# A change to a kernel

A Trainium2 kernel in Tile for eight cores. Each change is traced through the code before it is run; then its result is given, and at the end why.

## The kernel

This version passes the check below.

~~~python
from contextlib import ExitStack
import ml_dtypes
import numpy as np
import concourse.bass as bass
from concourse import mybir
F32 = mybir.dt.float32
BF = mybir.dt.bfloat16
I32 = mybir.dt.int32
ACT = mybir.ActivationFunctionType
ALU = mybir.AluOpType
AX = mybir.AxisListType
PSUM = bass.MemoryType.PSUM
ET = mybir.EngineType
EPS = 1e-5
RANKS = ("core_a", "core_b", "hbm")
SCALE = float(1.0 / np.sqrt(8.0))
SAFE = 40.0
def input_shard_spec():
    rows = (RANKS, None)
    spec = {"L0_attn_x": (RANKS, None, None)}
    for k in ("attn_wq", "attn_wk", "attn_wv", "attn_wo", "attn_w1", "attn_w2", "attn_w3", "ffn_h1_w", "ffn_h2_w", "ffn_w3_w"):
        spec["L0_" + k] = rows
    for k in ("ffn_h1_s", "ffn_h2_s", "ffn_w3_s"):
        spec["L0_" + k] = (RANKS,)
    return spec
def _const_table():
    p = np.arange(128)
    dk = p % 8
    pos = np.arange(512, dtype=np.float64)
    ang = pos[None, :] / np.power(10000.0, 2.0 * (dk // 2) / 8.0)[:, None]
    cos = np.cos(ang)
    sin = np.sin(ang) * np.where(dk % 2 == 0, -1.0, 1.0)[:, None]
    jm = ((p // 8) % 4)[:, None] == np.repeat(np.arange(4), 256)[None, :]
    return np.concatenate([cos, sin, jm], axis=1).astype(np.float32).astype(ml_dtypes.bfloat16)
def kernel(tc, ins, outs):
    nc = tc.nc
    I = {k[3:]: v[tuple(slice(None) for _ in v.shape)] for k, v in ins.items()}
    out = outs[0][:, :, :]
    ctab_d = nc.inline_tensor(_const_table(), name="ctab")
    with tc.tile_pool(name="sb", bufs=1) as sb, tc.tile_pool(name="wk", bufs=3) as wk, tc.tile_pool(
        name="pp", bufs=14
    ) as pp, ExitStack() as stack:
        P = {}
        def psum_phase(i, m):
            stack.close()
            P["m"] = m
            P["ps"] = stack.enter_context(tc.tile_pool(name=f"ps{i}", bufs=2, space=PSUM, reuse_waits="tile"))
        def s_tile(name):
            return P["ps"].tile([128, 2, 512], F32, name=name, tag="s", bufs=2)
        def m_tile(shape, name, dt=F32):
            return P["ps"].tile(shape, dt, name=name, tag="m", bufs=P["m"])
        psum_phase(1, 3)
        xb = sb.tile([128, 4, 128], BF, name="xb")
        def load_x(g, eng):
            eng.dma_start(out=xb[:, 2 * g : 2 * g + 2, :], in_=I["attn_x"][0, 256 * g : 256 * g + 256].rearrange("(t p) d -> p t d", p=128))
        def load_rows(name, key, eng):
            t = sb.tile([128, 4, I[key].shape[1]], BF, name=name)
            eng.dma_start(out=t[:], in_=I[key].rearrange("(p c) d -> p c d", c=4))
            return t
        def load_vec(name, key, c, eng):
            t = sb.tile([I[key].shape[0] // c, c], BF, name=name)
            eng.dma_start(out=t[:], in_=I[key].rearrange("(p c) -> p c", c=c))
            return t
        dum = sb.tile([128, 512], BF, name="dum")
        nc.vector.memset(dum[:], 0.0)
        ident = sb.tile([128, 128], BF, name="ident")
        nc.vector.memset(ident[:], 1.0)
        nc.gpsimd.affine_select(out=ident[:], in_=ident[:], compare_op=ALU.is_equal, fill=0.0, base=0, pattern=[[1, 128]], channel_multiplier=-1)
        neghalf = sb.tile([128, 8], F32, name="neghalf")
        nc.vector.memset(neghalf[:], -0.5)
        vaug = sb.tile([128, 4, 16, 9], BF, name="vaug")
        def load_plain(name, key, eng):
            t = sb.tile(list(I[key].shape), BF, name=name)
            eng.dma_start(out=t[:], in_=I[key])
            return t
        load_x(0, nc.sync)
        fw1 = load_rows("fw1", "ffn_w1_w", nc.scalar)
        s1b = load_vec("s1b", "ffn_w1_s", 4, nc.gpsimd)
        fw2 = load_rows("fw2", "ffn_w2_w", nc.scalar)
        fh1 = load_plain("fh1", "ffn_h1_w", nc.sync)
        t1b = load_vec("t1b", "ffn_h1_s", 1, nc.gpsimd)
        s2b = load_vec("s2b", "ffn_w2_s", 4, nc.gpsimd)
        load_x(1, nc.sync)
        fh2 = load_plain("fh2", "ffn_h2_w", nc.sync)
        t2b = load_vec("t2b", "ffn_h2_s", 1, nc.gpsimd)
        gw1 = load_plain("gw1", "attn_w1", nc.sync)
        gw3 = load_plain("gw3", "attn_w3", nc.sync)
        fw3 = load_plain("fw3", "ffn_w3_w", nc.sync)
        gw2 = load_plain("gw2", "attn_w2", nc.sync)
        aw = sb.tile([16, 4, 128], BF, name="aw")
        for i, k in enumerate(("wq", "wk", "wv", "wo")):
            nc.sync.dma_start(out=aw[:, i, :], in_=I["attn_" + k])
        ctab = sb.tile([128, 2048], BF, name="ctab_sb")
        nc.sync.dma_start(out=ctab[:], in_=ctab_d[:, :])
        cosT = ctab[:, 0:512]
        sinT = ctab[:, 512:1024]
        jmask = ctab[:, 1024:2048].rearrange("p (j q) -> p j q", j=4)
        tiny = sb.tile([128, 2], F32, name="tiny")
        nc.vector.memset(tiny[:], 0.0)
        def preload(fn):
            return nc.scalar.activation(tiny[:, 1:2], tiny[:, 0:1], fn)
        w1T = sb.tile([128, 4, 128], BF, name="w1T")
        w2T = sb.tile([128, 4, 128], BF, name="w2T")
        GW = ((64, 4), (64, 6), (16, 14))
        my = [sb.tile([128, m, n], BF, name=f"my{i}") for i, (m, n) in enumerate(GW)]
        ev = [sb.tile([128, 8, m * n], BF, name=f"ev{i}") for i, (m, n) in enumerate(GW)]
        full = [e[:].rearrange("p r (o c) -> p (r o) c", c=n) for e, (m, n) in zip(ev, GW)]
        def h1T(k, c):
            return full[0][:, 128 * c : 128 * c + 128, k]
        def h2T(k, c):
            return full[1][:, 128 * c : 128 * c + 128, k]
        def g1T(c):
            return full[1][:, 128 * c : 128 * c + 128, 4]
        def g3T(c):
            return full[1][:, 128 * c : 128 * c + 128, 5]
        def w3T(k):
            return full[2][:, :, k]
        def g2T(k):
            return full[2][:, :, 4 + k]
        woT = full[2][:, :, 8]
        awT = [full[2][:, :, 9 + i] for i in range(5)]
        def fw1T(c):
            return w1T[:, c, :]
        def fw2T(c):
            return w2T[:, c, :]
        def dcopy(o, i):
            nc.vector.tensor_copy(o, i)
        def acopy(o, i):
            nc.scalar.copy(o, i)
        def transposes(blocks, name):
            pt = m_tile([128, len(blocks), 128], name, BF)
            for i, b in enumerate(blocks):
                nc.tensor.transpose(pt[:, i, :], in_=b, identity=ident[:])
            return pt
        def stats(src, name):
            T = len(src)
            st = wk.tile([128, T, 6], F32, name="st" + name, tag="st")
            mv = wk.tile([128, T, 2], F32, name="mv" + name, tag="mv")
            for i, s in enumerate(src):
                nc.vector.bn_stats(st[:, i, :], s)
                nc.vector.bn_aggr(mv[:, i, :], st[:, i, :])
            return mv
        def rsqrt(src_ap, n, name):
            r = wk.tile([128, n], F32, name="r" + name, tag="rs")
            nc.gpsimd.tensor_tensor(r[:], src_ap, neghalf[:, 0:n], op=ALU.pow)
            return r
        def to_T(xn, n, dst, evac):
            pt = transposes([xn[:, i, :] for i in range(n)], "ptT")
            evac(dst, pt[:].rearrange("p a b -> p (a b)"))
        def layernorm_T(src, n, name, dst, evac):
            mv = stats(src, name)
            ve = wk.tile([128, n], F32, name="ve" + name, tag="ve")
            nc.vector.tensor_scalar(ve[:], mv[:, :, 1], EPS, None, op0=ALU.add)
            r = rsqrt(ve[:], n, name)
            xn = wk.tile([128, n, 128], BF, name="xn" + name, tag="xn")
            for i in range(n):
                nc.vector.tensor_scalar(xn[:, i, :], src[i], mv[:, i, 0:1], r[:, i : i + 1], op0=ALU.subtract, op1=ALU.mult)
            to_T(xn, n, dst, evac)
        def gate_mm(wa, wb, xT, W, c0, cols, tag, name):
            nch = cols // W
            p = s_tile("pg" + name) if cols == 512 else m_tile([128, 2, cols], "pg" + name)
            for a, w in enumerate((wa, wb)):
                for c in range(nch):
                    nc.tensor.matmul(p[:, a, c * W : c * W + W], lhsT=w(c0 + c), rhs=xT, start=True, stop=True)
            return p
        def flat(ap):
            return ap.rearrange("p c w -> p (c w)")
        def gate_silu(p, dst, W, c0, cols, name):
            sl = wk.tile([128, cols], BF, name="sl" + name, tag="sl")
            nc.scalar.activation(sl[:], p[:, 0, :], ACT.Silu)
            nc.vector.tensor_tensor(flat(dst[:, c0 : c0 + cols // W, :]), p[:, 1, :], sl[:], op=ALU.mult)
        def gate_tanh(p, dst, W, c0, cols, name):
            th = wk.tile([128, cols], F32, name="th" + name, tag="th")
            nc.scalar.activation(th[:], p[:, 0, :], ACT.Tanh, scale=0.5)
            u = wk.tile([128, cols], F32, name="u" + name, tag="u")
            nc.vector.scalar_tensor_tensor(u[:], th[:], 1.0, p[:, 0, :], op0=ALU.add, op1=ALU.mult)
            nc.vector.scalar_tensor_tensor(flat(dst[:, c0 : c0 + cols // W, :]), u[:], 0.5, p[:, 1, :], op0=ALU.mult, op1=ALU.mult)
        def hid_mm(wT, src, W, c0, name):
            p = m_tile([128, 512], "ph" + name)
            for c in range(512 // W):
                for k in range(4):
                    nc.tensor.matmul(p[:, c * W : c * W + W], lhsT=wT(k, c0 + c), rhs=src[:, k, :], start=(k == 0), stop=(k == 3))
            return p
        def hid_act(p, dst, W, c0):
            nc.scalar.activation(flat(dst[:, c0 : c0 + 512 // W, :]), p[:], ACT.Gelu)
        def down(a, wT, n, name):
            p = m_tile([128, n, 128], "pd" + name)
            for t in range(n):
                for k in range(4):
                    nc.tensor.matmul(p[:, t, :], lhsT=a[:, k, t * 128 : t * 128 + 128], rhs=wT(k), start=(k == 0), stop=(k == 3))
            return p
        def ln_stats(src, n, name):
            mv = stats(src, name)
            ve = wk.tile([128, n], F32, name="ve" + name, tag="ve")
            nc.vector.tensor_scalar(ve[:], mv[:, :, 1], EPS, None, op0=ALU.add)
            return mv, rsqrt(ve[:], n, name)
        def ln_apply(src, n, mv, r, name):
            xn = wk.tile([128, n, 128], BF, name="xn" + name, tag="xn")
            for i in range(n):
                nc.vector.tensor_scalar(xn[:, i, :], src[i], mv[:, i, 0:1], r[:, i : i + 1], op0=ALU.subtract, op1=ALU.mult)
            return xn
        x1 = [sb.tile([128, 2, 128], F32, name=f"x1_{g}") for g in range(2)]
        xT = [sb.tile([128, 256], BF, name=f"xT{g}") for g in range(2)]
        h0 = [sb.tile([128, 4, 256], BF, name=f"h0{g}") for g in range(2)]
        a1 = [sb.tile([128, 4, 256], BF, name=f"a1{g}") for g in range(2)]
        a2 = [sb.tile([128, 4, 256], BF, name=f"a2{g}") for g in range(2)]
        zz = [sb.tile([128, 2, 128], F32, name=f"zz{g}") for g in range(2)]
        hT = [sb.tile([128, 256], BF, name=f"hT{g}") for g in range(2)]
        qm = sb.tile([128, 4, 512], BF, name="qm")
        qk = [sb.tile([128, 2, 256], BF, name=f"qk{g}") for g in range(2)]
        mx = sb.tile([128, 2, 2], F32, name="mx")
        cn = sb.tile([128, 4, 16, 8], BF, name="cn")
        cxt, prs, sc, dmp = {}, {}, {}, {}
        def filler(n=1):
            for _ in range(n):
                nc.tensor.matmul(dmp["t"][:], lhsT=dum[:, 0:128], rhs=dum[:], start=True, stop=True)
        class Unit:
            pass
        def unit(tl):
            U = Unit()
            U.n, U.g, U.i0 = len(tl), tl[0] // 2, tl[0] % 2
            U.lo, U.W, U.tl = 128 * U.i0, 128 * U.n, tl
            U.x = [x1[U.g][:, U.i0 + i, :] for i in range(U.n)]
            U.name = f"u{tl[0]}"
            return U
        units = [unit((0,)), unit((1,)), unit((2, 3))]
        def ai_stats(U):
            U.mv = stats(U.x, "b" + U.name)
            U.ve = sb.tile([128, 2, U.n], F32, name="ve2" + U.name)
            nc.vector.tensor_scalar(U.ve[:, 0, :], U.mv[:, :, 1], 1.0 + EPS, EPS * EPS, op0=ALU.mult, op1=ALU.add)
        def ai_pow(U):
            U.r = rsqrt(U.ve[:, 0, :], U.n, "b" + U.name)
        def ai_z(U):
            nc.vector.tensor_scalar(U.ve[:, 1, :], U.mv[:, :, 1], EPS, None, op0=ALU.add)
            rz = rsqrt(U.ve[:, 1, :], U.n, "bz" + U.name)
            yield
            for i in range(U.n):
                nc.vector.tensor_scalar(zz[U.g][:, U.i0 + i, :], U.x[i], U.mv[:, i, 0:1], rz[:, i : i + 1], op0=ALU.subtract, op1=ALU.mult)
            yield
        def ai_T(U):
            hn = ln_apply(U.x, U.n, U.mv, U.r, "hn" + U.name)
            to_T(hn, U.n, hT[U.g][:, U.lo : U.lo + U.W], dcopy)
        def ai_qkv(U):
            h = hT[U.g][:, U.lo : U.lo + U.W]
            U.pa = m_tile([128, 2, U.W], "pqk")
            U.pb = m_tile([128, 2, U.W], "pqks")
            for p, o in ((U.pa, 0), (U.pb, 3)):
                for i in range(2):
                    nc.tensor.matmul(p[:, i, :], lhsT=awT[o + i], rhs=h, start=True, stop=True)
        def ai_v(U, ev_):
            pv = m_tile([128, U.n, 16, 8], "pv")
            for t in range(U.n):
                nc.tensor.matmul(pv[:, t, :, :], lhsT=hT[U.g][:, U.lo + t * 128 : U.lo + t * 128 + 128], rhs=awT[2], start=True, stop=True)
            ev_(vaug[:, U.tl[0] : U.tl[0] + U.n, :, 0:8], pv[:])
        def ai_rope(U):
            w = U.W
            t1 = wk.tile([128, 2, w], BF, name="t1", tag="t1")
            t2 = wk.tile([128, 2, w], BF, name="t2", tag="t2")
            sl = slice(U.tl[0] * 128, U.tl[0] * 128 + w)
            ls = slice(U.lo, U.lo + w)
            nc.vector.tensor_tensor(t1[:], U.pa[:], cosT[:, sl].unsqueeze(1).to_broadcast([128, 2, w]), op=ALU.mult)
            nc.vector.tensor_tensor(t2[:], U.pb[:], sinT[:, sl].unsqueeze(1).to_broadcast([128, 2, w]), op=ALU.mult)
            nc.vector.tensor_tensor(qk[U.g][:, :, ls], t1[:], t2[:], op=ALU.add)
            nc.vector.tensor_tensor(qm[:, :, sl], qk[U.g][:, 0, ls].unsqueeze(1).to_broadcast([128, 4, w]), jmask[:, :, 0:w], op=ALU.mult)
        def ai_max(g):
            nc.vector.tensor_reduce(mx[:, g, :], qk[g][:], axis=AX.X, op=ALU.max, apply_absolute_value=True)
        def scores(qb, gp, kb):
            s = s_tile("sc")
            for gi in range(2):
                r0 = 32 * (2 * gp + gi)
                nc.tensor.matmul(
                    s[:, gi, :],
                    lhsT=qk[kb // 2][r0 : r0 + 32, 1, (kb % 2) * 128 : (kb % 2) * 128 + 128],
                    rhs=qm[r0 : r0 + 32, :, qb * 128 : qb * 128 + 128],
                    start=True,
                    stop=True,
                    tile_position=(r0, 0),
                )
            return s
        def expo(qb, gp, kb, s):
            pr = pp.tile([128, 2, 512], BF, name="pr", tag="pr")
            nc.scalar.activation(pr[:], s[:], ACT.Exp, scale=SCALE)
            if kb == qb:
                v = pr[:].rearrange("p g (n w) -> p (g n) w", w=128)
                nc.gpsimd.affine_select(out=v, in_=v, compare_op=ALU.is_ge, fill=0.0, base=0, pattern=[[0, 8], [1, 128]], channel_multiplier=-1)
            prs[(qb, gp, kb)] = pr
        def av(qb, gp):
            if gp == 0:
                cxt[qb] = P["ps"].tile([128, 16, 9], F32, name="cx", tag="cx", bufs=1)
            for gi in range(2):
                for j in range(4):
                    h = 4 * (2 * gp + gi) + j
                    for kb in range(qb + 1):
                        nc.tensor.matmul(cxt[qb][:, h, :], lhsT=prs[(qb, gp, kb)][:, gi, j * 128 : j * 128 + 128], rhs=vaug[:, kb, h, :], start=(kb == 0), stop=(kb == qb))
        def normalise(qb):
            cx = cxt[qb]
            rc = wk.tile([128, 16, 1], F32, name="rc", tag="rc")
            nc.vector.reciprocal(rc[:], cx[:, :, 8:9])
            nc.vector.tensor_tensor(cn[:, qb], cx[:, :, 0:8], rc[:].to_broadcast([128, 16, 8]), op=ALU.mult)
        class Grp:
            pass
        grp = []
        for gi, tl in enumerate([(0, 1), (2,), (3,)]):
            G = Grp()
            G.tl, G.n, G.W, G.name = tl, len(tl), 128 * len(tl), f"g{gi}"
            for nm, shape, dt in (
                ("y", [128, G.n, 128], F32),
                ("zx", [128, G.n, 128], F32),
                ("x2", [128, G.n, 128], F32),
                ("yT", [128, G.W], BF),
                ("f", [128, 4, G.W], BF),
                ("xT", [128, G.W], BF),
                ("h0", [128, 4, G.W], BF),
                ("a1", [128, 4, G.W], BF),
                ("a2", [128, 4, G.W], BF),
                ("x3", [128, G.n, 128], BF),
                ("every", [128, 8, G.W], BF),
            ):
                setattr(G, nm, sb.tile(shape, dt, name=nm + G.name))
            G.xh = x1[tl[0] // 2][:, tl[0] % 2 : tl[0] % 2 + G.n, :]
            G.zh = zz[tl[0] // 2][:, tl[0] % 2 : tl[0] % 2 + G.n, :]
            grp.append(G)
        def gated(G, wa, wb, xT, dst, cols, name):
            prev = None
            for c0 in range(0, 4, cols // G.W):
                p = gate_mm(wa, wb, xT, G.W, c0, cols, "m", name)
                if prev is not None:
                    gate_tanh(prev[0], dst, G.W, prev[1], cols, name)
                prev = (p, c0)
                yield
            gate_tanh(prev[0], dst, G.W, prev[1], cols, name)
            yield
        def post1(G, cols, evac):
            n, tl = G.n, G.tl
            pt = transposes([cn[:, t].rearrange("p h d -> p (h d)") for t in tl], "ptc")
            cT = wk.tile([128, n, 128], BF, name="cT", tag="cT")
            evac(cT[:], pt[:])
            yield
            po = m_tile([128, n, 128], "po")
            for i in range(n):
                nc.tensor.matmul(po[:, i, :], lhsT=cT[:, i, :], rhs=woT, start=True, stop=True)
            nc.vector.tensor_tensor(G.y[:], po[:], G.zh, op=ALU.add)
            mv = stats([G.y[:, i, :] for i in range(n)], "c" + G.name)
            ms = wk.tile([128, n], F32, name="ms", tag="ms")
            nc.vector.tensor_tensor(ms[:], mv[:, :, 0], mv[:, :, 0], op=ALU.mult)
            nc.vector.scalar_tensor_tensor(ms[:], mv[:, :, 1], EPS, ms[:], op0=ALU.add, op1=ALU.add)
            r = rsqrt(ms[:], n, "c" + G.name)
            nc.gpsimd.tensor_tensor(G.zx[:], G.xh, G.y[:], op=ALU.add)
            yield
            hn = wk.tile([128, n, 128], BF, name="hm", tag="xn")
            for i in range(n):
                nc.vector.tensor_scalar(hn[:, i, :], G.y[:, i, :], r[:, i : i + 1], None, op0=ALU.mult)
            yield
            to_T(hn, n, G.yT[:], evac)
            yield
            yield from gated(G, g1T, g3T, G.yT[:], G.f, cols, "s" + G.name)
            pd = down(G.f, g2T, n, "e" + G.name)
            nc.vector.tensor_tensor(G.x2[:], pd[:], G.zx[:], op=ALU.add)
            x2 = [G.x2[:, i, :] for i in range(n)]
            mv, r = ln_stats(x2, n, "d" + G.name)
            yield
            xn = ln_apply(x2, n, mv, r, "d" + G.name)
            yield
            to_T(xn, n, G.xT[:], evac)
            yield
            yield from gated(G, fw1T, fw2T, G.xT[:], G.h0, cols, "h" + G.name)
        def post2(G):
            nch = 512 // G.W
            for wT, src, dst, nm in ((h1T, G.h0, G.a1, "i"), (h2T, G.a1, G.a2, "j")):
                for c0 in range(0, 4, nch):
                    p = hid_mm(wT, src, G.W, c0, nm + G.name)
                    hid_act(p, dst, G.W, c0)
                    yield
            pd = down(G.a2, w3T, G.n, "k" + G.name)
            nc.vector.tensor_tensor(G.x3[:], pd[:], G.x2[:], op=ALU.add)
            yield
        stack2 = ExitStack()
        stack2.enter_context(tc.manual_schedule(engines={ET.PE, ET.Activation, ET.DVE, ET.Pool}))
        preload(ACT.Silu)
        dmp["t"] = P["ps"].tile([128, 512], F32, name="dmt", tag="dm", bufs=1)
        filler(9)
        xs = [[xb[:, 2 * g + i, :] for i in range(2)] for g in range(2)]
        wsc = [sb.tile([128, 4, 128], BF, name=f"ws{i}") for i in range(2)]
        fh1s = sb.tile([64, 512], BF, name="fh1s")
        fh2s = sb.tile([64, 512], BF, name="fh2s")
        fw3s = sb.tile([16, 512], BF, name="fw3s")
        s2f = sb.tile([128, 4], F32, name="s2f")
        def small_T(pt, o, blk):
            n = blk.shape[0]
            nc.tensor.transpose(pt[:, o : o + n], in_=blk, identity=ident[0:n, 0:n])
        with tc.collective(replica_groups=[list(range(8))], shared_outs=[e[:] for e in ev], sems=3) as cc:
            def send(i):
                cc.remote_dma_broadcast_einops(ev[i][:], my[i][:].rearrange("p o c -> p (o c)"), remote_sem=cc.sems[i], repeat="R p f -> S p R f")
                cc.wait_inc(cc.sems[i], 16, acquire=[ev[i][:]])
            mv0, r0 = ln_stats(xs[0], 2, "a0")
            n2b = load_vec("n2b", "attn_norm2_w", 1, nc.gpsimd)
            s3b = load_vec("s3b", "ffn_w3_s", 1, nc.gpsimd)
            n1b = load_vec("n1b", "attn_norm1_w", 1, nc.gpsimd)
            nc.vector.tensor_scalar(fh1s[:], fh1[:], t1b[:], None, op0=ALU.mult)
            nc.vector.tensor_tensor(wsc[0][:], fw1[:], s1b[:].unsqueeze(2).to_broadcast([128, 4, 128]), op=ALU.mult)
            nc.scalar.copy(s2f[:], s2b[:])
            for c in range(3):
                nc.scalar.mul(wsc[1][:, c, :], fw2[:, c, :], s2f[:, c : c + 1])
            nc.vector.tensor_scalar(wsc[1][:, 3, :], fw2[:, 3, :], s2f[:, 3:4], None, op0=ALU.mult)
            pth = m_tile([128, 256], "pth1", BF)
            for k in range(4):
                small_T(pth, 64 * k, fh1s[:].rearrange("p (i k) -> p k i", k=4)[:, k, :])
            pt1 = transposes([wsc[0][:, c, :] for c in range(4)], "ptw")
            dcopy(my[0][:].rearrange("p o c -> p c o"), pth[:].rearrange("p (c o) -> p c o", c=4))
            send(0)
            acopy(w1T[:], pt1[:])
            filler(1)
            pt2 = transposes([wsc[1][:, c, :] for c in range(4)], "ptw")
            xn0 = ln_apply(xs[0], 2, mv0, r0, "a0")
            dcopy(w2T[:], pt2[:])
            to_T(xn0, 2, xT[0][:], acopy)
            nc.vector.tensor_scalar(fh2s[:], fh2[:], t2b[:], None, op0=ALU.mult)
            mv1, r1 = ln_stats(xs[1], 2, "a1")
            pth = m_tile([128, 384], "pth2", BF)
            for k in range(4):
                small_T(pth, 64 * k, fh2s[:, 128 * k : 128 * k + 128])
            small_T(pth, 256, gw1[:])
            small_T(pth, 320, gw3[:])
            m1 = my[1][:].rearrange("p o c -> p c o")
            pv_ = pth[:].rearrange("p (c o) -> p c o", c=6)
            dcopy(m1[:, 0:4], pv_[:, 0:4])
            nc.vector.tensor_scalar(m1[:, 4:6], pv_[:, 4:6], n2b[:], None, op0=ALU.mult)
            send(1)
            nc.gpsimd.memset(vaug[:], 1.0)
            pA = [gate_mm(fw1T, fw2T, xT[0][:], 256, c, 512, "s", "a") for c in (0, 2)]
            xn1 = ln_apply(xs[1], 2, mv1, r1, "a1")
            gate_silu(pA[0], h0[0], 256, 0, 512, "a")
            to_T(xn1, 2, xT[1][:], dcopy)
            gate_silu(pA[1], h0[0], 256, 2, 512, "a")
            pB = [gate_mm(fw1T, fw2T, xT[1][:], 256, c, 512, "s", "b") for c in (0, 2)]
            nc.vector.tensor_scalar(fw3s[:], fw3[:], s3b[:], 0.5, op0=ALU.mult, op1=ALU.mult)
            p3 = m_tile([128, 192], "pth3", BF)
            for k in range(4):
                small_T(p3, 16 * k, fw3s[:, 128 * k : 128 * k + 128])
                small_T(p3, 64 + 16 * k, gw2[:, 128 * k : 128 * k + 128])
            for i, j in enumerate((3, 0, 1, 2)):
                small_T(p3, 128 + 16 * i, aw[:, j, :])
            m2 = my[2][:].rearrange("p o c -> p c o")
            pv_ = p3[:].rearrange("p (c o) -> p c o", c=12)
            dcopy(m2[:, 0:9], pv_[:, 0:9])
            nc.vector.tensor_scalar(m2[:, 9:12], pv_[:, 9:12], n1b[:], None, op0=ALU.mult)
            for t in range(2):
                nc.vector.tensor_scalar(
                    m2[:, 12:14].rearrange("p c (m t) -> p c m t", t=2)[:, :, :, t],
                    pv_[:, 9:11].rearrange("p c (m t) -> p c m t", t=2)[:, :, :, 1 - t],
                    n1b[:],
                    None,
                    op0=ALU.mult,
                )
            send(2)
            gate_silu(pB[0], h0[1], 256, 0, 512, "b")
            gate_silu(pB[1], h0[1], 256, 2, 512, "b")
            preload(ACT.Gelu)
            for g in range(2):
                for c in (0, 2):
                    p = hid_mm(h1T, h0[g], 256, c, f"b{g}")
                    hid_act(p, a1[g], 256, c)
        for c in (0, 2):
            p = hid_mm(h2T, a1[0], 256, c, "c0")
            hid_act(p, a2[0], 256, c)
        p = hid_mm(h2T, a1[1], 256, 0, "c1")
        hid_act(p, a2[1], 256, 0)
        pd = down(a2[0], w3T, 2, "d0")
        for i in range(2):
            nc.vector.tensor_tensor(x1[0][:, i, :], pd[:, i, :], xb[:, i, :], op=ALU.add)
            ai_stats(units[i])
            ai_pow(units[i])
        p = hid_mm(h2T, a1[1], 256, 2, "c1")
        hid_act(p, a2[1], 256, 2)
        preload(ACT.Exp)
        filler(2)
        hn = [ln_apply(U.x, U.n, U.mv, U.r, "hn" + U.name) for U in units[:2]]
        to_T(hn[0], 1, hT[0][:, 0:128], dcopy)
        pdB = down(a2[1], w3T, 2, "d1")
        to_T(hn[1], 1, hT[0][:, 128:256], dcopy)
        ai_qkv(units[0])
        filler(1)
        ai_rope(units[0])
        ai_qkv(units[1])
        filler(4)
        sc[0] = scores(0, 0, 0)
        sc[1] = scores(0, 1, 0)
        ai_v(units[0], acopy)
        ai_v(units[1], acopy)
        ai_rope(units[1])
        nc.vector.tensor_tensor(x1[1][:], pdB[:], xb[:, 2:4, :], op=ALU.add)
        ai_stats(units[2])
        filler(2)
        psum_phase(2, 2)
        dmp["t"] = P["ps"].tile([128, 512], F32, name="dmt", tag="dm", bufs=1)
        work = [(qb, gp, kb) for qb in range(4) for gp in range(2) for kb in [qb, *range(qb)]]
        def side_b():
            U = units[2]
            ai_pow(U)
            yield
            ai_T(U)
            yield
            ai_qkv(U)
            yield
            ai_rope(U)
            yield
            ai_v(U, dcopy)
            yield
            for U in units:
                yield from ai_z(U)
            ai_max(0)
            yield
            ai_max(1)
            yield
        bg = [side_b()]
        def step_bg():
            for g in list(bg):
                try:
                    next(g)
                except StopIteration:
                    bg.remove(g)
        pend = []
        LAG = 2
        def flush_av():
            q_, g_, _ = pend.pop(0)
            av(q_, g_)
            if g_ == 1:
                normalise(q_)
                for G in grp[:-1]:
                    if G.tl[-1] == q_:
                        bg.append(post1(G, 256, dcopy))
        for i, (qb, gp, kb) in enumerate(work):
            expo(qb, gp, kb, sc.pop(i))
            if i >= 1:
                step_bg()
            if pend and i - pend[0][2] >= LAG:
                flush_av()
            filler(1)
            if i + 2 < len(work):
                sc[i + 2] = scores(*work[i + 2])
            if i + 1 == len(work) or work[i + 1][:2] != (qb, gp):
                pend.append((qb, gp, i))
        while pend[:-1]:
            flush_av()
        av(*pend[0][:2])
        normalise(3)
        psum_phase(3, 4)
        p3 = post1(grp[2], 512, acopy)
        first = True
        while bg:
            step_bg()
            next(p3)
        preload(ACT.Gelu)
        rest = post2(grp[0]), post2(grp[1])
        live = [p3, *rest]
        def chain(*gs):
            for g in gs:
                yield from g
        others = chain(*rest)
        alive = True
        for _ in p3:
            next(others, None)
        for _ in others:
            pass
        for _ in post2(grp[2]):
            pass
        stack2.close()
        with tc.collective(replica_groups=[list(range(8))], shared_outs=[G.every[:] for G in grp], sems=3) as cc:
            for G, sem in zip(grp, cc.sems):
                cc.remote_dma_broadcast_einops(G.every[:], G.x3[:].rearrange("p t d -> p (t d)"), remote_sem=sem, repeat="R p f -> S p R f")
            for G, sem in zip(grp, cc.sems):
                cc.wait_inc(sem, 16, acquire=[G.every[:]])
        for G, eng in zip(grp, (nc.sync, nc.sync, nc.sync)):
            for i, t in enumerate(G.tl):
                eng.dma_start(
                    out=out[:, 128 * t : 128 * t + 128, :].rearrange("b p d -> p b d"),
                    in_=G.every[:, :, i * 128 : i * 128 + 128],
                )
~~~

## The check

Each version is built for the chip and then run in the instruction-level simulator with its race detector on. The run must end, and the outputs must be finite and agree with the reference within bounds. A version can fail by a data race, a semaphore race, a deadlock, NaN or inf, wrong values, a read of memory that it has not written, or a refusal by the build. The simulator fills memory that was never written with NaN and refuses most reads of bytes that still belong to an earlier tile. Tile gives a tile its slot at its first write; tiles of one tag take their slots in the order in which the code first writes them, while other ready work may be reordered; a deadlock over slots is found when the kernel is built. The race detector takes semaphore waits and drains, with what follows from them, as order. Queue order serves between TensorE's matmuls and transposes, except in the row-tile case below; on another engine it does not order a compute instruction's write after an earlier compute instruction's read, whatever the distance. It also counts as data races, when nothing orders them, two engines on one PSUM bank and 32-partition quadrant, reads included; two matmuls from different row tiles of one tiling mode into one bank and quadrant; and two Pool instructions in which different Q7 cores both read or both write the same 16 partitions, the cores being counted from each operand's start partition. A wait on an engine's compute instruction covers its earlier compute instructions. Most reads of SBUF or PSUM bytes last written under another tensor's name are refused, padding included.

## Change 1, to the kernel above

~~~diff
--- before.py
+++ after.py
@@ -75,14 +75,13 @@
             return t
         load_x(0, nc.sync)
         fw1 = load_rows("fw1", "ffn_w1_w", nc.scalar)
-        s1b = load_vec("s1b", "ffn_w1_s", 4, nc.gpsimd)
+        fh1 = load_plain("fh1", "ffn_h1_w", nc.gpsimd)
+        s1b = load_vec("s1b", "ffn_w1_s", 4, nc.sync)
         fw2 = load_rows("fw2", "ffn_w2_w", nc.scalar)
-        fh1 = load_plain("fh1", "ffn_h1_w", nc.sync)
+        s2b = load_vec("s2b", "ffn_w2_s", 4, nc.sync)
         t1b = load_vec("t1b", "ffn_h1_s", 1, nc.gpsimd)
-        s2b = load_vec("s2b", "ffn_w2_s", 4, nc.gpsimd)
         load_x(1, nc.sync)
         fh2 = load_plain("fh2", "ffn_h2_w", nc.sync)
-        t2b = load_vec("t2b", "ffn_h2_s", 1, nc.gpsimd)
         gw1 = load_plain("gw1", "attn_w1", nc.sync)
         gw3 = load_plain("gw3", "attn_w3", nc.sync)
         fw3 = load_plain("fw3", "ffn_w3_w", nc.sync)
@@ -176,13 +175,13 @@
             nc.vector.scalar_tensor_tensor(u[:], th[:], 1.0, p[:, 0, :], op0=ALU.add, op1=ALU.mult)
             nc.vector.scalar_tensor_tensor(flat(dst[:, c0 : c0 + cols // W, :]), u[:], 0.5, p[:, 1, :], op0=ALU.mult, op1=ALU.mult)
         def hid_mm(wT, src, W, c0, name):
-            p = m_tile([128, 512], "ph" + name)
+            p = s_tile("ph" + name)[:, 0, :] if P.get("tail") else m_tile([128, 512], "ph" + name)[:]
             for c in range(512 // W):
                 for k in range(4):
                     nc.tensor.matmul(p[:, c * W : c * W + W], lhsT=wT(k, c0 + c), rhs=src[:, k, :], start=(k == 0), stop=(k == 3))
             return p
         def hid_act(p, dst, W, c0):
-            nc.scalar.activation(flat(dst[:, c0 : c0 + 512 // W, :]), p[:], ACT.Gelu)
+            nc.scalar.activation(flat(dst[:, c0 : c0 + 512 // W, :]), p, ACT.Gelu)
         def down(a, wT, n, name):
             p = m_tile([128, n, 128], "pd" + name)
             for t in range(n):
@@ -393,46 +392,55 @@
                 cc.remote_dma_broadcast_einops(ev[i][:], my[i][:].rearrange("p o c -> p (o c)"), remote_sem=cc.sems[i], repeat="R p f -> S p R f")
                 cc.wait_inc(cc.sems[i], 16, acquire=[ev[i][:]])
             mv0, r0 = ln_stats(xs[0], 2, "a0")
+            t2b = load_vec("t2b", "ffn_h2_s", 1, nc.gpsimd)
             n2b = load_vec("n2b", "attn_norm2_w", 1, nc.gpsimd)
             s3b = load_vec("s3b", "ffn_w3_s", 1, nc.gpsimd)
             n1b = load_vec("n1b", "attn_norm1_w", 1, nc.gpsimd)
-            nc.vector.tensor_scalar(fh1s[:], fh1[:], t1b[:], None, op0=ALU.mult)
             nc.vector.tensor_tensor(wsc[0][:], fw1[:], s1b[:].unsqueeze(2).to_broadcast([128, 4, 128]), op=ALU.mult)
             nc.scalar.copy(s2f[:], s2b[:])
             for c in range(3):
                 nc.scalar.mul(wsc[1][:, c, :], fw2[:, c, :], s2f[:, c : c + 1])
+            nc.vector.tensor_scalar(fh1s[:], fh1[:], t1b[:], None, op0=ALU.mult)
+            pt1 = transposes([wsc[0][:, c, :] for c in range(4)], "ptw")
+            acopy(w1T[:], pt1[:])
             nc.vector.tensor_scalar(wsc[1][:, 3, :], fw2[:, 3, :], s2f[:, 3:4], None, op0=ALU.mult)
             pth = m_tile([128, 256], "pth1", BF)
             for k in range(4):
                 small_T(pth, 64 * k, fh1s[:].rearrange("p (i k) -> p k i", k=4)[:, k, :])
-            pt1 = transposes([wsc[0][:, c, :] for c in range(4)], "ptw")
+            pt2 = transposes([wsc[1][:, c, :] for c in range(4)], "ptw")
+            xn0 = ln_apply(xs[0], 2, mv0, r0, "a0")
             dcopy(my[0][:].rearrange("p o c -> p c o"), pth[:].rearrange("p (c o) -> p c o", c=4))
             send(0)
-            acopy(w1T[:], pt1[:])
-            filler(1)
-            pt2 = transposes([wsc[1][:, c, :] for c in range(4)], "ptw")
-            xn0 = ln_apply(xs[0], 2, mv0, r0, "a0")
             dcopy(w2T[:], pt2[:])
             to_T(xn0, 2, xT[0][:], acopy)
             nc.vector.tensor_scalar(fh2s[:], fh2[:], t2b[:], None, op0=ALU.mult)
             mv1, r1 = ln_stats(xs[1], 2, "a1")
+            pA = [gate_mm(fw1T, fw2T, xT[0][:], 256, 0, 512, "s", "a")]
             pth = m_tile([128, 384], "pth2", BF)
             for k in range(4):
                 small_T(pth, 64 * k, fh2s[:, 128 * k : 128 * k + 128])
             small_T(pth, 256, gw1[:])
             small_T(pth, 320, gw3[:])
+            pA.append(gate_mm(fw1T, fw2T, xT[0][:], 256, 2, 512, "s", "a"))
+            gate_silu(pA[0], h0[0], 256, 0, 512, "a")
+            n2f = sb.tile([128, 1], F32, name="n2f")
+            nc.scalar.copy(n2f[:], n2b[:])
             m1 = my[1][:].rearrange("p o c -> p c o")
             pv_ = pth[:].rearrange("p (c o) -> p c o", c=6)
-            dcopy(m1[:, 0:4], pv_[:, 0:4])
-            nc.vector.tensor_scalar(m1[:, 4:6], pv_[:, 4:6], n2b[:], None, op0=ALU.mult)
+            acopy(m1[:, 0:4], pv_[:, 0:4])
+            nc.scalar.mul(m1[:, 4:6], pv_[:, 4:6], n2f[:])
             send(1)
             nc.gpsimd.memset(vaug[:], 1.0)
-            pA = [gate_mm(fw1T, fw2T, xT[0][:], 256, c, 512, "s", "a") for c in (0, 2)]
             xn1 = ln_apply(xs[1], 2, mv1, r1, "a1")
-            gate_silu(pA[0], h0[0], 256, 0, 512, "a")
-            to_T(xn1, 2, xT[1][:], dcopy)
             gate_silu(pA[1], h0[0], 256, 2, 512, "a")
+            to_T(xn1, 2, xT[1][:], acopy)
             pB = [gate_mm(fw1T, fw2T, xT[1][:], 256, c, 512, "s", "b") for c in (0, 2)]
+            gate_silu(pB[0], h0[1], 256, 0, 512, "b")
+            gate_silu(pB[1], h0[1], 256, 2, 512, "b")
+            preload(ACT.Gelu)
+            for c in (0, 2):
+                p = hid_mm(h1T, h0[0], 256, c, "b0")
+                hid_act(p, a1[0], 256, c)
             nc.vector.tensor_scalar(fw3s[:], fw3[:], s3b[:], 0.5, op0=ALU.mult, op1=ALU.mult)
             p3 = m_tile([128, 192], "pth3", BF)
             for k in range(4):
@@ -453,13 +461,9 @@
                     op0=ALU.mult,
                 )
             send(2)
-            gate_silu(pB[0], h0[1], 256, 0, 512, "b")
-            gate_silu(pB[1], h0[1], 256, 2, 512, "b")
-            preload(ACT.Gelu)
-            for g in range(2):
-                for c in (0, 2):
-                    p = hid_mm(h1T, h0[g], 256, c, f"b{g}")
-                    hid_act(p, a1[g], 256, c)
+            for c in (0, 2):
+                p = hid_mm(h1T, h0[1], 256, c, "b1")
+                hid_act(p, a1[1], 256, c)
         for c in (0, 2):
             p = hid_mm(h2T, a1[0], 256, c, "c0")
             hid_act(p, a2[0], 256, c)
@@ -482,21 +486,21 @@
         filler(1)
         ai_rope(units[0])
         ai_qkv(units[1])
-        filler(4)
+        filler(2)
         sc[0] = scores(0, 0, 0)
         sc[1] = scores(0, 1, 0)
-        ai_v(units[0], acopy)
-        ai_v(units[1], acopy)
-        ai_rope(units[1])
         nc.vector.tensor_tensor(x1[1][:], pdB[:], xb[:, 2:4, :], op=ALU.add)
         ai_stats(units[2])
+        ai_pow(units[2])
+        ai_rope(units[1])
         filler(2)
+        for U in units[:2]:
+            ai_v(U, dcopy)
         psum_phase(2, 2)
         dmp["t"] = P["ps"].tile([128, 512], F32, name="dmt", tag="dm", bufs=1)
         work = [(qb, gp, kb) for qb in range(4) for gp in range(2) for kb in [qb, *range(qb)]]
         def side_b():
             U = units[2]
-            ai_pow(U)
             yield
             ai_T(U)
             yield
@@ -520,7 +524,7 @@
                 except StopIteration:
                     bg.remove(g)
         pend = []
-        LAG = 2
+        LAG = 3
         def flush_av():
             q_, g_, _ = pend.pop(0)
             av(q_, g_)
@@ -535,7 +539,7 @@
                 step_bg()
             if pend and i - pend[0][2] >= LAG:
                 flush_av()
-            filler(1)
+            filler(2 if i < 6 else 1)
             if i + 2 < len(work):
                 sc[i + 2] = scores(*work[i + 2])
             if i + 1 == len(work) or work[i + 1][:2] != (qb, gp):
@@ -544,22 +548,19 @@
             flush_av()
         av(*pend[0][:2])
         normalise(3)
-        psum_phase(3, 4)
-        p3 = post1(grp[2], 512, acopy)
-        first = True
-        while bg:
-            step_bg()
-            next(p3)
+        P["tail"] = True
         preload(ACT.Gelu)
-        rest = post2(grp[0]), post2(grp[1])
-        live = [p3, *rest]
         def chain(*gs):
             for g in gs:
                 yield from g
-        others = chain(*rest)
-        alive = True
-        for _ in p3:
-            next(others, None)
+        others = chain(post2(grp[0]), post2(grp[1]))
+        for _ in post1(grp[2], 512, acopy):
+            if bg:
+                step_bg()
+            else:
+                next(others, None)
+        while bg:
+            step_bg()
         for _ in others:
             pass
         for _ in post2(grp[2]):
~~~

### Trace

1. Hunks, in diff order.
- Loads: `fh1` moves to the gpsimd queue, `s1b` and `s2b` to sync, and `t2b` moves into the collective block.
- `hid_mm` returns an AP: half of an `s` tile when `P["tail"]` is set, else the whole `m` tile. `hid_act` takes `p`.
- Collective block: `pt1` and `w1T` go earlier, `my[0]` later. `pA[0]` precedes `pth2`. `my[1]` is written by ScalarE through the new `n2f`. The `xT[1]` evacuation moves to ScalarE. The pB silus and `hid_mm(h1T, h0[0])` precede `send(2)`.
- Attention start: the `x1[1]` add, stats and pow of unit 2 go before `ai_rope(units[1])`; `ai_v` moves last, on VectorE.
- `LAG = 3`, and more fillers.
- Tail: `psum_phase(3, 4)` is gone, so tag `m` stays at 2 slots; the interleaving is rewritten.

2. Loads. Is any vector read before its DMA is coded? `t2b` is assigned after `mv0` and first read by `fh2s`, many lines later. `fh1`, `s1b`, `s2b` and `t1b` are all loaded before the block. None casts or transposes, so the Trainium skill's DMA page permits either queue type. The `[128,4]` and `[64,512]` destinations are unchanged.

3. `hid_mm`. Its callers are the b, c0 and c1 calls and `post2`; each passes `p` only to `hid_act`. `[128,2,512]` fp32 is 4 KiB per partition, so `[:, 0, :]` is exactly one 2 KiB bank. With W=256, columns 0:256 and 256:512 are written as two finished groups; the second start clears bits in that bank, but the first sum is complete and no longer accumulates. The activation reads all 512 written columns; the other bank is not read. `P.get("tail")` is unset until after `normalise(3)`, and `post2` runs only after that.

4. `m` slots in phase 1 (3). pt1 is evacuated at once. pth1 and pt2 are live together, then `dcopy(my[0]...)` and `dcopy(w2T...)` follow; ptT is third at most. pth2 is held across the second pA, which is an `s` tile. `s` holds pA0 and pA1; pB0 needs `gate_silu(pA[0])`, already coded. ScalarE runs silu(pA0), n2f, the two my[1] writes, silu(pA1), then the xT[1] evacuation; each needs only earlier PE work. No engine waits on its own later line here.

5. Is the new ScalarE write legal? `nc.scalar.mul(m1[:, 4:6], pv_[:, 4:6], n2f[:])` reads bf16 PSUM, writes bf16 SBUF and takes an fp32 [128,1] scale. The PSUM page allows ScalarE reads of any dtype at element alignment. `n2f` is written by `nc.scalar.copy(n2f[:], n2b[:])` before it; columns 0:4 and 4:6 of my[1] are covered before `send(1)`. Both readers of pth2 are one engine, so no two-engine pair of reads arises there.

6. Can the earlier `hid_mm(h1T, h0[0]...)` block across cores? It needs `ev[0]`, filled by each core's `send(0)`. That needs `my[0]`, from fh1s and local PE work before any read of ev. `send(2)` now follows PE work waiting on ev[0], yet no core's `send(0)` depends on another's `send(2)`. The h2T reads come after `send(1)`. The engine of `wait_inc` is not printed, but its order after each send is unchanged.

7. Attention start. Live `m`: pdB, pa0, pb0 fill three slots. `ai_rope(units[0])` precedes the qkv of unit 1, freeing pa0 and pb0. The pdB read then comes before rope 1, and pv0 and pv1 follow rope 1. `scores(0, …)` reads only tile 0's columns of qk and qm; tile 1 is first needed by `scores(1, …)` at i=0, after rope 1. `vaug` for tiles 0 and 1 is written before the first `av`, at i=3. `U.r` of unit 2 lives from the early pow to `ai_T` at i=2, the third `rs` buffer; the next `rs` tile is `rz` at i=6.

8. LAG 3. There are 20 work items. Flushes: (0,0) at i=3, (0,1) at 4, (1,0) at 6, (1,1) at 8, (2,0) at 11, (2,1) at 14, (3,0) at 18. The largest live set of `pr` is items 12 to 18, seven against 14. The side_b generator keeps its step count: the bare `yield` at i=1, ai_T at 2, qkv 3, rope 4, before `scores` 6 at the end of i=4. ai_v is at 5 and zz at 7, 9 and 11. post1(grp0) starts at i=9 and reads zz[0] at i=10, after both halves. One cx tile suffices, since `normalise(q)` precedes `av(q+1, 0)`.

9. Tail with two `m` slots: can three generators each need one? A PE write held up by a tile whose reader lies behind that write's own evacuation would be a cycle. At i=19 grp0 has done step 11 (holding none) and grp1 step 5 (holding one gate tile). Each trip runs grp2, then grp0, then grp1.
- Trip 1: pt beside grp1's tile; grp0 ptT; grp1 second gate, then tanh. At most two.
- Trip 2: po beside grp1's second; grp0's first gate takes the other; grp1's tanh frees one.
- Trip 3: grp0's second gate, then tanh of the first; grp1's pd takes the freed slot.
- Trip 4: grp2 ptT beside grp0's one; grp0's third gate follows.
- Trip 5: grp2's gate is an `s` tile; grp0's fourth gate, tanh of the third; grp1 ptT. Two.
- Trip 6: grp0 releases; grp1's gate takes one.
- Trip 7: grp2 pd beside it; grp0 stops; grp1's second gate.
- Trips 8 and 9: grp1 releases and stops.

The count never passes two, so each PE write has a slot freed by earlier lines.

10. `s` in the tail. At trip 10 grp2's gate tile is held across a yield while post2(grp0) takes the second `s` slot, and `hid_act` frees it before the next yield. Trip 11 does tanh first. The score tiles are all read by i=19. `others` advances only when `bg` is empty, so `G.h0` and `G.x2` of both groups are already written.

11. Other tags in the tail: `rs`, `mv` and `xn` hold at most one per generator, three buffers in all. `cT` crosses one yield. `preload(ACT.Gelu)` earlier at most changes the table switches.

12. Weighing. The riskiest new access is the two-slot `m` ring shared by three generators in the tail; trips 2 and 5 fill it, and the evacuations before each yield, with `gate_tanh(prev[0], …)`, close it. A residual doubt is the builder's slot choice there. No fault is found; the forecast is a pass.

Verdict before the run: it passes the check (chance of passing: 84 in 100).

### Result

The version passed the check.

## Why change 1 passed

A near version read memory that it had not written, or went out of bounds:

~~~text
concourse.bass_interp.WorkerFailure: Worker process crashed during simulation: 1 (exit code 1), 2 (exit code 1), 3 (exit code 1), 4 (exit code 1), 5 (exit code 1), 6 (exit code 1), 7 (exit code 1), 8 (exit code 1)
Worker 1 raised RuntimeError: Attempt to read data for sbuf tensor qk1_172 (id: 49) accessed memory that's uninitialized
(The other workers' errors are in this exception's `raised`, and on stderr.)
~~~

From that version to this one:

~~~diff
--- before.py
+++ after.py
@@ -503,5 +503,4 @@
             U = units[2]
             yield
-            yield
             ai_T(U)
             yield
~~~

The tightest spot is `side_b`. Item 6 of `work` is `(2, 0, 2)`, the first with `kb // 2 == 1`, so `scores(*work[i + 2])` at i=4 reads `qk[1]` and columns 256:384 of `qm`. Only `ai_rope(units[2])` writes those bytes.

`step_bg()` first runs at i=1 and advances `side_b` one yield per trip: the bare `yield` at 1, `ai_T` at 2, `ai_qkv` at 3, `ai_rope` at 4. In each trip `step_bg()` stands before the scores, so the write is coded just ahead of the read, with no trip to spare. Moving `ai_pow(units[2])` out of `side_b` while keeping one `yield` preserves that count.

The near version has a second bare `yield`. Rope falls to i=5, and the scores of i=4 read a tile that nothing has written yet. The message says so: "sbuf tensor qk1_172 ... accessed memory that's uninitialized"; `qk1` is the name given to `qk[1]`. The count comes from the code and the refusal from the message. Tile's ordering gives no help, since it follows the accesses as coded and the writer is coded after the reader.

The two-slot `m` ring of the tail also holds: a recount of the trips never exceeds two live tiles.

The trace in hindsight. The forecast was right. Step 8 decided it: "rope 4, before `scores` 6 at the end of i=4". The near version's message confirms that this spot has no slack. Step 12 ranked the `m` ring as riskiest, but the near run failed at the `side_b` count.

Recounted: flushes at 3, 4, 6, 8, 11, 14 and 18; seven live `pr` tiles; `zz` at 7, 9 and 11; and the trips of step 9. Two details are loose and do not move the forecast. Step 4's "each needs only earlier PE work" leaves out that the `n2f` copy needs the `n2b` load, which is coded earlier. Step 6 speaks of the engine of `wait_inc`, but by default that call occupies none: it makes this core's later accesses of the acquired buffer wait for the count.

Step 2's "None casts" rests on input dtypes that are not printed; for the loads on sync the passing build bears it out, as the plain sync loads into BF tiles already did. The builder's slot choice, left open in step 12, is settled by the build. Behaviour on a chip is not run.

To carry over. When work is moved into or out of a generator stepped once per loop trip, recount which trip each remaining stage runs in, and check that every stage that writes a tile is still coded before the first read of the bytes it writes, which may stand in the same trip.
